# A change to a kernel

A Trainium2 kernel in raw Bass. Each change is traced through the code before it is run; then its result is given, and at the end why.

## The inputs

From the reference program:

~~~python
kernel_name = 'mk_prb_d4_jaxref_r8_e63c30'
~~~

The reference program's inputs, by name, type and shape:

~~~text
L0_attn_x: float32 [4, 1024, 128]
L0_attn_W: float32 [128, 128]
L0_attn_bias: float32 [128]
L0_ffn_W_r: float32 [128, 128]
L0_ffn_W_k: float32 [128, 128]
L0_ffn_W_v: float32 [128, 128]
L0_ffn_mu_r: float32 [128]
L0_ffn_mu_k: float32 [128]
L1_attn_qkv: float32 [128, 3, 16, 64]
L1_attn_out_w: float32 [16, 64, 128]
L1_attn_rpe_bias: float32 [16, 256]
L1_ffn_gate_w: float32 [128, 8]
L1_ffn_gate_b: float32 [8]
L1_ffn_w1: float32 [8, 128, 512]
L1_ffn_b1: float32 [8, 512]
L1_ffn_w2: float32 [8, 512, 128]
L1_ffn_b2: float32 [8, 128]
L1_ffn_ln_g: float32 [128]
L1_ffn_ln_b: float32 [128]
L2_attn_Wq: float32 [128, 128]
L2_attn_Wk: float32 [128, 128]
L2_attn_Wv: float32 [128, 128]
L2_attn_Wo: float32 [128, 128]
L2_ffn_router_w: float32 [128, 8]
L2_ffn_router_b: float32 [8]
L2_ffn_w1: float32 [8, 128, 512]
L2_ffn_b1: float32 [8, 512]
L2_ffn_w2: float32 [8, 512, 128]
L2_ffn_b2: float32 [8, 128]
L2_ffn_ow1: float32 [128, 512]
L2_ffn_ob1: float32 [512]
L2_ffn_ow2: float32 [512, 128]
L2_ffn_ob2: float32 [128]
L3_attn_conv_w: float32 [128, 1, 3]
L3_attn_maa_x: float32 [128]
L3_attn_maa_w: float32 [128]
L3_attn_maa_k: float32 [128]
L3_attn_maa_v: float32 [128]
L3_attn_maa_r: float32 [128]
L3_attn_maa_g: float32 [128]
L3_attn_maa_w1: float32 [128, 160]
L3_attn_maa_w2: float32 [5, 32, 128]
L3_attn_time_decay: float32 [128]
L3_attn_decay_w1: float32 [128, 64]
L3_attn_decay_w2: float32 [64, 128]
L3_attn_Wr: float32 [128, 128]
L3_attn_Wk: float32 [128, 128]
L3_attn_Wv: float32 [128, 128]
L3_attn_Wg: float32 [128, 128]
L3_attn_Wo: float32 [128, 128]
L3_attn_ln_w: float32 [128]
L3_attn_ln_b: float32 [128]
L3_attn_gate_w: float32 [128, 128]
L3_attn_gate_b: float32 [128]
L3_ffn_W_r: float32 [128, 128]
L3_ffn_W_k: float32 [128, 128]
L3_ffn_W_v: float32 [128, 128]
L3_ffn_mu_r: float32 [128]
L3_ffn_mu_k: float32 [128]
~~~

## The kernel

This version passes the check below. Parts that the changes do not touch are left out, as marked.

~~~python
import concourse.bass as bass
from concourse import mybir
from contextlib import ExitStack
import numpy as np
F32 = mybir.dt.float32
BF16 = mybir.dt.bfloat16
U32 = mybir.dt.uint32
I32 = mybir.dt.int32
ALU = mybir.AluOpType
ACT = mybir.ActivationFunctionType
AX = mybir.AxisListType
P = 128
B, T = 4, 1024
# ... lines 14 to 16 left out
CH = 512
# ... lines 18 to 23 left out
    def sb(self, name, shape, dt=F32):
        return self.ctx.enter_context(self.nc.sbuf_tensor(f"{self.tag}_{name}", shape, dt))
    def ps(self, name, shape=(P, CH), dt=F32):
        return self.ctx.enter_context(self.nc.psum_tensor(f"{self.tag}_{name}", list(shape), dt))
    def sem(self, name):
        s = self.nc.alloc_semaphore(f"{self.tag}_{name}")
        self.sems.append(s)
        return s
# ... lines 32 to 35 left out
def load_columns(sp, sem, dst, src, lo=0, hi=None):
    hi = hi or src.shape[1]
    cuts = list(range(lo, hi, 2048)) + [hi]
# ... lines 39 to 42 left out
    ph = Phase(nc, "init")
    loaded, made = ph.sem("loaded"), ph.sem("made")
    small_in, blank, scanned, filled, cut = (ph.sem(n) for n in ("smallin", "blank", "scanned", "filled", "cut"))
    K = P - 1
    H, S = 16, 256
# ... lines 48 to 84 left out
            dve.tensor_tensor_scan(t1[:, K:K + S], G["WA"][0:H, rpe[0]:rpe[0] + S], zero[:, 0:S], 0.0, ALU.add,
                                   ALU.add).then_inc(scanned, 1)
            dve.tensor_scalar(t2, dist, G["WA"][0:H, slopes[0]:slopes[0] + 1], None, ALU.mult).then_inc(cut, 1)
# ... lines 88 to 107 left out
    ph = Phase(nc, tag)
    X, XNT = G["X"], G["XNT"]
    stats = ph.sb("stats", [P, NT, 6])
    mean, half, sq, m2, var, sd, rstd = (ph.sb(n, [P, NT]) for n in ("mean", "half", "sq", "m2", "var", "sd", "rstd"))
# ... lines 112 to 146 left out
            def scaled(h):
                dve.wait_ge(rstd_done, h + 1)
                for c in range(h * H // CT, (h + 1) * H // CT):
                    for n in range(c * CT, (c + 1) * CT):
                        ins = scale(dve, n)
                    ins.then_inc(xn_dve, 1)
# ... lines 153 to 186 left out
    ph = Phase(nc, tag)
# ... lines 188 to 190 left out
    dx, xr, xk, sig, kr, k2, prod, delta = (ph.sb(n, [P, 2, CH]) for n in ("dx", "xr", "xk", "sig", "kr", "k2", "prod", "delta"))
# ... lines 192 to 199 left out
    dx_done, mixed, rk_done, sig_done, relu_done, k2_done, v_done, prod_done, delta_done, tr_done, x_done, wc_psum, wc_done = (
        ph.sem(n) for n in names)
# ... lines 202 to 206 left out
            def mix(c):
                s = c % 2
                dve.tensor_tensor(dx[:, s, :], tokens(c, 1), tokens(c, 0), ALU.subtract).then_inc(dx_done, 1)
                if c >= 2:
                    dve.wait_ge(rk_done, c - 1)
                dve.wait_ge(dx_done, c + 1)
                dve.scalar_tensor_tensor(xr[:, s, :], dx[:, s, :], mu_r, tokens(c, 0), ALU.mult, ALU.add)
                dve.scalar_tensor_tensor(xk[:, s, :], dx[:, s, :], mu_k, tokens(c, 0), ALU.mult, ALU.add).then_inc(mixed, 1)
# ... lines 215 to 227 left out
            def add(c):
                dve.wait_ge(tr_done, c + 1)
                rows = X[:, c * CT:(c + 1) * CT, :]
                dve.tensor_tensor(rows, rows, pst[c % NV][:, :].rearrange("p (k d) -> p k d", k=CT), ALU.add).then_inc(x_done, 1)
# ... lines 232 to 300 left out
def attention(nc, G, tag, wq_all, wk_all, wv_all, wo_all, tab, scale, w1, w2, trips, sp_extra, pool_extra, join=None):
    ph = Phase(nc, tag)
# ... lines 303 to 330 left out
    pA, pC = ([ph.ps(f"{n}{h}") for h in range(2)] for n in "AC")
    pair = ph.ps("B", (P, HG, CH))
# ... lines 333 to 336 left out
    pP = ph.ps("P")
# ... lines 338 to 341 left out
    t_ps, t_sb_a, t_sb_d, pv_ps, o_sb, y_ps, x_sb = (
        ph.sem(n) for n in ("tps", "tsba", "tsbd", "pvps", "osb", "yps", "xsb"))
# ... lines 344 to 717 left out
            def add(bank, p, j, hook):
                if p < 0:
                    return
                if join:
                    join["settled"](dve, hook)
                dve.wait_ge(y_ps, p * 2 + j + 1)
                b = p % B
                xv = groups(X[:, b * TT:(b + 1) * TT, :].rearrange("p (g k) d -> p g (k d)", g=4), j)
                dve.tensor_tensor(xv, xv, bank[:, :].rearrange("p (g t) -> p g t", g=2), ALU.add).then_inc(x_sb, 1)
# ... lines 727 to 765 left out
    ph = Phase(nc, "a2")
# ... lines 767 to 772 left out
    NS = 3
    mix = G["XR"][:, :, :].rearrange("p a b -> p (a b)").rearrange("p (i t c) -> p i t c", i=IT, t=TT)
# ... lines 775 to 809 left out
    e_ps, e_sb, weighed, o_sb, r_inv = (ph.sem(n) for n in ("eps", "esb", "weighed", "osb", "rinvs"))
# ... lines 811 to 814 left out
        half, first_n, without = (0, 0, OUT1) if n < MAXIMA else (1, MAXIMA, OUT0)
# ... lines 816 to 831 left out
    ring = {}
    def take(*use):
        ring[use] = len(ring)
    def take_pair(it, pair):
        for half in range(2):
# ... lines 837 to 1090 left out
    ph = Phase(nc, "a2o")
    X = G["X"]
    mix = G["XR"][:, :, :].rearrange("p a b -> p (a b)").rearrange("p (i t c) -> p i t c", i=4 * B, t=TT)
    rows = ph.sb("rows", [P, 2, CT, 4, 32])
    mT = ph.sb("mT", [P, 2, CH])
    pT = [ph.ps(f"T{i}") for i in range(2)]
    pY = [ph.ps(f"Y{i}") for i in range(2)]
    r_sb, t_ps, t_sb, y_ps, y_sb = (ph.sem(n) for n in ("rsb", "tps", "tsb", "yps", "ysb"))
# ... lines 1099 to 1146 left out
    ph = Phase(nc, "f1r")
    XNT, XR = G["XNT"], G["XR"]
    E, W, TL = 8, R["width"], R["tiles"]
# ... lines 1150 to 1152 left out
    io, lgt, mx, both, cum, tot, run, pos = (ph.sb(n, wide) for n in ("io", "lgt", "mx", "both", "cum", "tot", "run", "pos"))
# ... lines 1154 to 1160 left out
    count, first = ph.sb("count", [P, E]), ph.sb("first", [P, E])
# ... lines 1162 to 1165 left out
    pL, pC, pD, pE = (ph.ps(n) for n in ("L", "C", "D", "E"))
    const, own, bias_sb, bias_ps, lg_ps, both_sb, cnt_ps, dif_sb, ex_sb = (
        ph.sem(n) for n in ("const", "own", "biassb", "biasps", "lgps", "bothsb", "cntps", "difsb", "exsb"))
    ends_sb, ends_ps, past_sb, eid_ps, rows_out = (
        ph.sem(n) for n in ("endssb", "endsps", "pastsb", "eidps", "rowsout"))
# ... lines 1171 to 1275 left out
    ph = Phase(nc, "f1t")
    FC, NW = 4, 3
    W, TL = R["width"], R["tiles"]
# ... lines 1279 to 1288 left out
    pY = [ph.ps(f"Y{i}", (P, P)) for i in range(2)]
# ... lines 1290 to 1292 left out
    w_ok, b_ok, x_ps, x_sb, up, gelu, down, sum_sb, y_sb, spread_ps, spread_sb = (
        ph.sem(n) for n in ("wok", "bok", "xps", "xsb", "up", "gelu", "down", "sumsb", "ysb", "spreadps", "spreadsb"))
# ... lines 1295 to 1396 left out
def routing(nc, G, layer):
    W, TL = P + 1, 2 * NT + 8
    def sb(name, shape, dt):
        return layer.enter_context(nc.sbuf_tensor("f1" + name, shape, dt))
# ... lines 1401 to 1403 left out
    R["rows"] = nc.dram_tensor("f1_rows", [N, P], F32).ap()
# ... lines 1405 to 1407 left out
    R["ring_in"] = [nc.alloc_semaphore(f"f1_ringin{n}") for n in range(3)]
    R["sent"] = [nc.alloc_semaphore(f"f1_sent{n}") for n in range(3)]
    return R
def dispatch(R):
    ring, ring_in, sent = R["ring"], R["ring_in"], R["sent"]
# ... lines 1413 to 1425 left out
def collect(G, R, wts, join):
    def fetch(sp):
        G["in2_n"] = load_columns(sp, G["in2"], G["WB"], wts[1])
        join["load"](sp)
    def gather(pool, k):
        c, t = divmod(k, NT)
        place = bass.IndirectOffsetOnAxis(ap=R["slot"][:, c, t:t + 1], axis=0)
        if c == 0:
            pool.indirect_dma_start(out=R["acc"][:, t, :], out_offset=None, in_=R["outs"][:, :], in_offset=place)\
                .then_inc(R["gathered"], 16)
        else:
            if t == 0:
                pool.wait_ge(R["gathered"], 16 * NT)
            pool.indirect_dma_start(out=R["acc"][:, t, :], out_offset=None, in_=R["outs"][:, :], in_offset=place,
                                    compute_op=ALU.add).then_inc(R["joined"], 16)
    return fetch, gather
def moe_join(nc, G, rows, R, free):
# ... lines 1443 to 1450 left out
    mean, half, sq, m2, var, sd, rstd, shift = (carve(NT) for _ in range(8))
# ... lines 1452 to 1464 left out
    def vector(dve, step, x_sb, outputs):
# ... lines 1466 to 1491 left out
        if 0 <= pair < PAIRS and part == 2:
            xv = X[:, 2 * pair:2 * pair + 2, :]
# ... lines 1494 to 1517 left out
def front(nc, G, rw, rb, w1, b1, w2, b2, ow1, ob1, ow2, rows, buf, ybuf, wq, wk, wv, V9, qstack, kstack, scale, R):
    ph = Phase(nc, "f2")
    X, XNT, XR = G["X"], G["XNT"], G["XR"]
    E, FC, CAP = 8, 4, 160
    SL = E * CAP
    ST = SL // P
# ... lines 1524 to 1542 left out
        ph.sb(n, [P, NT]) for n in ("eid", "rank", "valid", "inval", "spare", "slot", "scf", "gaf", "tmp"))
# ... lines 1544 to 1547 left out
    pY = [ph.ps(f"Y{i}") for i in range(2)]
# ... lines 1549 to 1552 left out
        ph.sem(n) for n in ("biassb", "biasps", "lgps", "own", "onehot", "cntps", "slots"))
    o_up, o_relu, o_down, o_sum, o_add = (ph.sem(n) for n in ("oup", "orelu", "odown", "osum", "oadd"))
    v_ps, v_sb, j_ps, j_high, j_rest, j_mid, j_low = (
        ph.sem(n) for n in ("vps", "vsb", "jps", "jhigh", "jrest", "jmid", "jlow"))
    parts_out = [ph.sem(f"partsout{n}") for n in range(NP)]
    bt_ps, bt_sb, up, act_up, dve_up, down, act_down, yt_ps, yt_sb = (
        ph.sem(n) for n in ("btps", "btsb", "up", "actup", "dveup", "down", "actdown", "ytps", "ytsb"))
    SR = qstack.shape[1]
# ... lines 1561 to 1563 left out
    groups = [list(range(k, min(k + CT, ST))) for k in range(0, ST, CT)]
# ... lines 1565 to 1568 left out
    with nc.Block() as block:
        @block.sync
        def _(sp):
# ... lines 1572 to 1576 left out
            for j in range(1, JOBS, 2):
                b, s, _, place = job(j)
                stack = (qstack, kstack)[s]
                for a in range(3):
                    sp.wait_ge((j_high, j_mid, j_low)[a], j + 1)
                    for n, pair in enumerate(PAIRS):
                        if pair[s] == a:
                            dst = bass.AP(stack.tensor, (b * 16 * SR + n * 8) * T, [[SR * T, 16], [T, 8], [1, T]])
# ... lines 1585 to 1610 left out
        def _(pe):
# ... lines 1612 to 1702 left out
            def turn(n):
                group = groups[n]
# ... lines 1705 to 1725 left out
        def _(act):
# ... lines 1727 to 1738 left out
            def high(j):
                b, s, half, place = job(j)
# ... lines 1741 to 1743 left out
                act.activation(parts[:, place, 0, half * CH:(half + 1) * CH], pS[j % 2][:, :], ACT.Copy,
                               scale=(scale, 1.0)[s]).then_inc(j_high, 1)
# ... lines 1746 to 1770 left out
        def _(dve):
# ... lines 1772 to 1789 left out
            def split(j):
                b, s, half, place = job(j)
                cols = slice(half * CH, (half + 1) * CH)
# ... lines 1793 to 1871 left out
def wkv(nc, G, tag, w, mixer, spare, out):
    ph = Phase(nc, tag)
    X, XNT = G["X"], G["XNT"]
    HK = 8
    GN_EPS = 1e-5 * 64
    NS = B * HK
    spare = list(spare)
    def tile(name, pair=False):
# ... lines 1880 to 1892 stand in the diff
    pC = [ph.ps(f"C{i}") for i in range(2)]
    mw_r, mw_k, mw_v, mu_r, mu_k = mixer
    EARLY = 4
    SLOT = (0, 1, 2, 0, 0, 1, 2, 0)
    LAST_IN = (None, None, None, 0, 3, 1, 2, 4)
# ... lines 1898 to 1904 stand in the diff
        ph.sem(n) for n in ("ldx", "lmixed", "lrk", "lrelu", "lk2", "lsig", "lv", "ldelta", "ltr", "lx"))
    stored = ph.sem("stored")
# ... lines 1907 to 1934 stand in the diff
        return XNT[:, b, by + h * CH:by + (h + 1) * CH]
    with nc.Block() as block:
        @block.sync
        def _(sp):
            def store(c, n):
                sp.dma_start(rows_out[:, c * CT:(c + n) * CT, :], X[:, c * CT:(c + n) * CT, :]).then_inc(stored, 16)
            sp.wait_ge(l_x, EARLY)
            for b in range(2):
                sp.wait_ge(emptied["out"], 2 * b + 2)
# ... lines 1944 to 1949 left out
            sp.wait_ge(emptied["out"], 7)
            sp.wait_ge(l_x, 7)
            store(6, 1)
            sp.wait_ge(emptied["out"], 8)
            sp.wait_ge(l_x, 8)
            store(7, 1)
# ... lines 1956 to 2008 stand in the diff
                elif kind == "var":
                    pe.wait_ge(emptied["cen"], count)
                    ins = pe.matmul(out[:, :], w["mean8"], sq[:, cut], start=True, stop=True)
                else:
                    pe.wait_ge(gn_sb, b + 1)
                    for t in range(CT):
# ... lines 2015 to 2020 stand in the diff
                    pe.wait_ge(xv_sb, 2 * b + 2)
                if n >= 2:
                    pe.wait_ge(scanned, n - 1)
                else:
                    pe.wait_ge(l_x, EARLY)
                for cut in cuts:
                    ins = pe.matmul(pV[n % 2][:, cut], w["Wv8"][:, v * P:(v + 1) * P], xv[b % 2][:, cut], start=True, stop=True)
# ... lines 2028 to 2046 stand in the diff
                if LAST_IN[c] is not None:
                    pe.wait_ge(l_x, LAST_IN[c] + 1)
                if c >= EARLY:
                    pe.wait_ge(scanned, NS)
# ... lines 2051 to 2056 left out
            def turn(c):
                s = SLOT[c]
                pe.wait_ge(l_delta, c + 1)
                for t in range(CT):
# ... lines 2061 to 2090 stand in the diff
                for v in range(HK):
# ... lines 2092 to 2109 stand in the diff
            turn(4)
# ... lines 2111 to 2117 stand in the diff
        @block.scalar
# ... lines 2119 to 2137 stand in the diff
                        ins = act.copy(k[s][:, cut], src[:, :])
# ... lines 2139 to 2144 stand in the diff
                        ins = act.activation(sq[:, cut], src[:, :], ACT.Square)
                    else:
                        ins = act.activation(rs[:, cut], src[:, :], ACT.Ln, bias=eps[:, 0:1])
                    ins.then_inc(emptied[kind], 1)
            def decay(b):
                act.wait_ge(emptied["d2"], 2 * b + 2)
                act.activation(dec[b % 2][:, :], dec[b % 2][:, :], ACT.Exp, scale=-1.0).then_inc(dec_sb, 1)
            def deviation(b):
                act.wait_ge(emptied["var"], 2 * b + 2)
                act.activation(rs[:, :], rs[:, :], ACT.Exp, scale=-0.5).then_inc(rs_sb, 1)
            def shape(b):
                act.wait_ge(g1_sb, b + 1)
                act.activation(sq[:, :], yc[:, :], ACT.Identity, bias=w["ln_b"], scale=w["ln_w"]).then_inc(g2_sb, 1)
            def chunk(c):
                s = SLOT[c]
                act.wait_ge(l_rk, c + 1)
                if c == EARLY:
                    act.wait_ge(sum_sb, NS)
                act.activation(mkr[s], low[s], ACT.Relu).then_inc(l_relu, 1)
# ... lines 2164 to 2170 stand in the diff
            chunk(0)
# ... lines 2172 to 2205 stand in the diff
            chunk(5)
            evacuate("var", B - 1)
            deviation(B - 1)
# ... lines 2209 to 2212 left out
        def _(dve):
            def begin(b):
# ... lines 2215 to 2241 stand in the diff
                dve.wait_ge(rs_sb, b + 1)
                dve.wait_ge(yc_sb, 2 * b + 2)
                dve.tensor_tensor(yc[:, :], yc[:, :], rs[:, :], ALU.mult).then_inc(g1_sb, 1)
            def final(b):
                dve.wait_ge(g2_sb, b + 1)
                dve.wait_ge(emptied["g"], 2 * b + 2)
                dve.tensor_tensor(yg[:, :], sq[:, :], g[b % 2][:, :], ALU.mult).then_inc(gn_sb, 1)
# ... lines 2249 to 2256 left out
            dve.tensor_scalar(less[:, :], w["conv_w"][:, 1:2], -1.0, None, ALU.add).then_inc(consts, 1)
# ... lines 2258 to 2265 left out
            def weighed(c):
                s = SLOT[c]
                dve.wait_ge(l_v, c + 1)
                dve.wait_ge(l_sig, c + 1)
                if LAST_IN[c] is not None:
                    dve.wait_ge(l_tr, LAST_IN[c] + 1)
                dve.tensor_tensor(mdelta[s], msig[s], low[s], ALU.mult).then_inc(l_delta, 1)
            def collect(c):
                rows = X[:, c * CT:(c + 1) * CT, :]
                dve.wait_ge(l_tr, c + 1)
                if c == EARLY:
                    dve.wait_ge(emptied["out"], 2 * B - 2)
                dve.tensor_tensor(rows, rows, high[SLOT[c]].rearrange("p (k d) -> p k d", k=CT), ALU.add).then_inc(l_x, 1)
            dve.wait_ge(consts, 3)
            interpolate(0)
# ... lines 2281 to 2299 stand in the diff
                for v in range(HK):
                    n, s = b * HK + v, v % 2
                    dve.wait_ge(v_ps, n + 1)
                    if v == 0:
# ... lines 2304 to 2327 stand in the diff
            interpolate(5)
            interpolate(6)
            weighed(4)
            interpolate(7)
            collect(4)
            weighed(5)
# ... lines 2334 to 2344 left out
def pack(inputs):
    a = {k: np.asarray(v) for k, v in inputs.items()}
    cols, at = [[], [], []], {}
    def put(name, m, part=0):
        m = np.asarray(m)
        if m.shape[0] < P:
            m = np.concatenate([m, np.zeros((P - m.shape[0], m.shape[1]), m.dtype)], 0)
        at[name] = (part, sum(c.shape[1] for c in cols[part]), m.shape[1])
        cols[part].append(m)
# ... lines 2354 to 2373 left out
    put("rb", a["L2_ffn_router_b"].reshape(8, 1), 1)
    put("x1", a["L2_ffn_w1"].transpose(1, 0, 2).reshape(P, 4096), 1)
    put("xb1", a["L2_ffn_b1"].reshape(32, P).T, 1)
    put("x2", a["L2_ffn_w2"].reshape(32, P, P).transpose(1, 0, 2).reshape(P, 4096), 1)
    put("xb2", a["L2_ffn_b2"].T, 1)
    put("ow1", a["L2_ffn_ow1"], 1)
# ... lines 2380 to 2398 stand in the diff
    with ExitStack() as ctx:
        def sb(name, shape, dt=F32):
            return ctx.enter_context(nc.sbuf_tensor(name, shape, dt))
        G = dict(X=sb("X", [P, NT, P]), XNT=sb("XNT", [P, B, TP]), XR=sb("XR", [P, NT, P]),
                 WA=sb("WA", [P, max(wts[0].shape[1], wts[2].shape[1])]), ident=sb("ident", [P, P]),
                 tri=sb("tri", [P, P]), ones=sb("ones", [P, P]), eps=sb("eps", [P, 1]), x_dram=x)
# ... lines 2405 to 2407 left out
        def w(name, rows=P):
            part, lo, n = at[name]
            return (G["WA"], G["WB"], G["WA"])[part][0:rows, lo:lo + n]
        tab1 = nc.dram_tensor("tab1", [16, P - 1 + T], F32).ap()
        qstack = nc.dram_tensor("qstack", [B * 16, 54, T], BF16).ap()
        kstack = nc.dram_tensor("kstack", [B * 16, 54, T], BF16).ap()
# ... lines 2414 to 2434 left out
        if "2" in stages:
            buf = nc.dram_tensor("slots", [8 * 160 + N, P], F32).ap()
            ybuf = nc.dram_tensor("slot_out", [8 * 160 + 1, P], F32).ap()
            with nc.sbuf_tensor("V9", [P, 4 * B, 4, TT, 9], F32) as V9, nc.sbuf_tensor("f2place", [P, NT], U32) as place:
# ... lines 2439 to 2445 left out
        layernorm(nc, G, "n3", lambda sp: sp.wait_ge(in3, load_columns(sp, in3, G["WA"], wts[2])))
        if "3" in stages:
# ... lines 2448 to 2454 stand in the diff
            spare += [rows[:, lo:lo + T] for lo in range(0, NT * P, T)]
            wkv(nc, G, "a3", aw, tuple(w("L3" + n) for n in ("W_r", "W_k", "W_v", "mu_r", "mu_k")), spare, out)
# ... lines 2457 to 2468 left out
~~~

## The check

Each version is built for the chip and then run in the instruction-level simulator with its race detector on. The run must end, and the outputs must be finite and agree with the reference within bounds. A version can fail by a data race, a semaphore race, a deadlock, NaN or inf, wrong values, a read of memory that it has not written, or a refusal by the build. The simulator fills memory that was never written with NaN and refuses most reads of bytes that still belong to an earlier tile.

## Change 1, to the kernel above

~~~diff
--- before.py
+++ after.py
@@ -1880,13 +1880,14 @@
         if pair:
             return [tile(f"{name}{i}") for i in range(2)]
         return spare.pop() if spare else ph.sb(name, [P, T])
-    r, k, dec, g, gate, xv = (tile(n, True) for n in ("r", "k", "dec", "g", "gate", "xv"))
-    ca, dx, x5, t5a, xw, xk, xr, xg = (tile(n) for n in ("ca", "dx", "x5", "t5a", "xw", "xk", "xr", "xg"))
+    r, k, dec, g, gate, xv, dx = (tile(n, True) for n in ("r", "k", "dec", "g", "gate", "xv", "dx"))
+    ca, cc, x5, t5a, xw, xk, xr, xg = (tile(n) for n in ("ca", "cc", "x5", "t5a", "xw", "xk", "xr", "xg"))
     yg, yc, sq, rs = (tile(n) for n in ("yg", "yc", "sq", "rs"))
-    Sf, Sr = (tile(n, True) for n in ("Sf", "Sr"))
-    Ss = tile("Ss")
+    Sf = tile("Sf", True)
+    NR = 4
+    Sr = [tile(f"Sr{i}") for i in range(NR)]
     Sb = ph.sb("Sb", [P, 2, T + 1])
-    t5b, td = ph.sb("t5b", [32, T]), ph.sb("td", [64, T])
+    t5b, td = ph.sb("t5b", [64, CH]), ph.sb("td", [P, CH])
     eps, centre, less = ph.sb("geps", [P, 1]), ph.sb("centre", [P, P]), ph.sb("less", [P, 1])
     pV = kv = [ph.ps(f"V{i}", (P, T)) for i in range(2)]
     pY = ph.ps("Y", (P, T))
@@ -1898,7 +1899,7 @@
     mdx, mxr, mxk = (ph.sb(n, [P, 3, CH]) for n in ("mdx", "mxr", "mxk"))
     mkr = [Sf[0][:, 0:CH], Sf[0][:, CH:T], Sf[1][:, 0:CH]]
     mdelta = [Sr[0][:, 0:CH], Sr[0][:, CH:T], Sr[1][:, 0:CH]]
-    msig = [Sf[1][:, CH:T], Sr[1][:, CH:T], Ss[:, 0:CH]]
+    msig = [Sf[1][:, CH:T], Sr[1][:, CH:T], Sr[2][:, 0:CH]]
     low = [t[:, 0:CH] for t in (*pV, pY)]
     high = [t[:, CH:T] for t in (*pV, pY)]
     l_dx, l_mixed, l_rk, l_relu, l_k2, l_sig, l_v, l_delta, l_tr, l_x = (
@@ -1907,28 +1908,36 @@
     rows_out = out.rearrange("(n p) d -> p n d", p=P)
     consts, ca_sb, x5_sb, dec_sb, xv_sb, rs_sb, g1_sb, g2_sb, gn_sb, yg_sb = (
         ph.sem(n) for n in ("consts", "casb", "x5sb", "decsb", "xvsb", "rssb", "g1sb", "g2sb", "gnsb", "ygsb"))
-    dx1, dx2, xv1, ln_sb, de_sb, yc_sb = (ph.sem(n) for n in ("dx1", "dx2", "xv1", "lnsb", "desb", "ycsb"))
+    dx1, dx2, xm_sb, yc_sb = (ph.sem(n) for n in ("dx1", "dx2", "xmsb", "ycsb"))
     v_ps, kv_ps, scanned, sum_sb, sr_sb, y_ps, c_ps = (
         ph.sem(n) for n in ("vps", "kvps", "scanned", "sumsb", "srsb", "yps", "cps"))
     KINDS = ("t5a", "t5b", "gate", "m_w", "m_k", "d1", "m_v", "d2", "m_r", "k", "m_g", "r", "g", "cen", "var", "out")
     emptied = {kind: ph.sem("e" + kind.replace("_", "")) for kind in KINDS}
     cuts = (slice(0, CH), slice(CH, T))
     mixed = dict(w=xw, k=xk, r=xr, g=xg)
-    FIRST = ("t5a", "t5b", "gate", "m_w", "m_k", "d1", "m_v", "d2", "m_r", "k", "m_g", "r", "g")
-    NEXT = {0: ("t5a", "t5b", "gate"), 1: ("m_w",), 2: ("d1", "m_k"), 3: ("d2", "m_v"), 4: ("k", "m_r"), 5: ("r", "m_g"), 6: ("g",)}
-    LAST = {0: ("cen",), 1: ("var",), 6: ("out",)}
+    NEXT = {0: ((("t5a", 0),), (("t5a", 1),), (("t5b", 0),)),
+            1: ((("m_w", 0), ("m_v", 0)),),
+            2: ((("m_w", 1), ("m_v", 1)),),
+            3: ((("d1", 0),), (("m_k", 0), ("m_r", 0))),
+            4: ((("d2", 0), ("d2", 1)), (("m_k", 1), ("m_r", 1))),
+            5: ((("k", 0),), (("k", 1),), (("m_g", 0), ("m_g", 1))),
+            6: ((("r", 0),), (("r", 1),), (("gate", 0),), (("gate", 1),)),
+            7: ((("g", 0),), (("g", 1),))}
+    LAST = {2: ((("cen", 0),), (("cen", 1),)), 3: ((("var", 0),), (("var", 1),)), 7: ((("out", 0),), (("out", 1),))}
     def products(b, v):
-        after = [(kind, b + 1) for kind in NEXT.get(v, ()) if b + 1 < B]
-        front = [(kind, b - 1) for kind in LAST.get(v, ()) if b]
-        return after + front if v == 6 else front + after
-    ring = [(kind, 0, h) for kind in FIRST for h in range(2)]
+        after = [tuple((kind, b + 1, h) for kind, h in group) for group in NEXT[v]] if b + 1 < B else []
+        front = [tuple((kind, b - 1, h) for kind, h in group) for group in LAST.get(v, ())] if b else []
+        return after + front if v == 7 else front + after
+    ring = [(kind, 0, h) for v in range(HK) for group in NEXT[v] for kind, h in group]
     for b in range(B):
         for v in range(HK):
-            ring += [(kind, c, h) for kind, c in products(b, v) for h in range(2)]
+            ring += [key for group in products(b, v) for key in group]
     ring += [(kind, B - 1, h) for kind in ("cen", "var", "out") for h in range(2)]
     place = {key: n for n, key in enumerate(ring)}
     def bank(kind, b, h):
         return pC[place[kind, b, h] % 2]
+    def count_of(kind, b, h):
+        return b + 1 if kind in ("t5b", "d1") else 2 * b + h + 1
     def tokens(c, by):
         return XNT[:, c // 2, by + c % 2 * CH:by + (c % 2 + 1) * CH]
     def shifted(b, h, by):
@@ -1956,53 +1965,89 @@
             sp.wait_ge(stored, 16 * 6)
         @block.gpsimd
         def _(pool):
+            def conv(b, h):
+                cut, n = cuts[h], 2 * b + h + 1
+                pool.wait_ge(ca_sb, n)
+                pool.tensor_tensor(dx[b % 2][:, cut], dx[b % 2][:, cut], ca[:, cut], ALU.add).then_inc(dx1, 1)
+                pool.wait_ge(dx1, n)
+                pool.tensor_tensor(dx[b % 2][:, cut], dx[b % 2][:, cut], cc[:, cut], ALU.add).then_inc(dx2, 1)
+            def begin(b):
+                for h in range(2):
+                    cut, n = cuts[h], 2 * b + h + 1
+                    pool.wait_ge(xm_sb, n - 2)
+                    pool.tensor_tensor(x5[:, cut], x5[:, cut], shifted(b, h, 1), ALU.add).then_inc(x5_sb, 1)
+            def add_x(b):
+                for h in range(2):
+                    cut, n = cuts[h], 2 * b + h + 1
+                    pool.wait_ge(emptied["m_v"], n)
+                    pool.tensor_tensor(xv[b % 2][:, cut], xv[b % 2][:, cut], shifted(b, h, 1), ALU.add).then_inc(xv_sb, 1)
+            def scaled(b):
+                pool.wait_ge(rs_sb, b + 1)
+                pool.wait_ge(yc_sb, 2 * b + 2)
+                pool.tensor_tensor(yc[:, :], yc[:, :], rs[:, :], ALU.mult).then_inc(g1_sb, 1)
+            def final(b):
+                pool.wait_ge(g2_sb, b + 1)
+                pool.wait_ge(emptied["g"], 2 * b + 2)
+                pool.tensor_tensor(yg[:, :], sq[:, :], g[b % 2][:, :], ALU.mult).then_inc(gn_sb, 1)
             pool.memset(eps[:, :], GN_EPS)
             pool.memset(Sb[:, :, T:T + 1], 0.0).then_inc(consts, 1)
+            pool.wait_ge(l_mixed, EARLY)
+            conv(1, 0)
+            conv(1, 1)
+            begin(1)
             for b in range(B):
                 for v in range(HK):
-                    n, s = b * HK + v, v % 2
+                    n, s, q = b * HK + v, v % 2, v % NR
                     if v == 0:
                         pool.wait_ge(emptied["r"], 2 * b + 2)
-                    if n >= 2:
-                        pool.wait_ge(y_ps, n - 1)
+                    if n >= NR:
+                        pool.wait_ge(y_ps, (n - NR) // 2 + 1)
                     pool.wait_ge(scanned, n + 1)
-                    if n:
-                        pool.wait_ge(sr_sb, n)
-                    pool.tensor_tensor(Ss[:, :], Sf[s][:, :], Sb[:, s, 1:T + 1], ALU.add).then_inc(sum_sb, 1)
+                    pool.tensor_tensor(Sr[q][:, :], Sf[s][:, :], Sb[:, s, 1:T + 1], ALU.add).then_inc(sum_sb, 1)
                     pool.wait_ge(sum_sb, n + 1)
-                    pool.tensor_tensor(Sr[s][:, :], Ss[:, :], r[b % 2][:, :], ALU.mult).then_inc(sr_sb, 1)
+                    pool.tensor_tensor(Sr[q][:, :], Sr[q][:, :], r[b % 2][:, :], ALU.mult).then_inc(sr_sb, 1)
+                    if v in (0, 1) and b + 2 < B:
+                        conv(b + 2, v)
+                    if v == 2 and b + 1 < B:
+                        add_x(b + 1)
+                    if v == 3 and b:
+                        scaled(b - 1)
+                    if v == 4 and b + 2 < B:
+                        begin(b + 2)
+                    if v == 5 and b:
+                        final(b - 1)
         @block.tensor
         def _(pe):
-            def product(kind, b, h):
+            def free(kind, b, h):
                 n = place[kind, b, h]
-                out, cut, count = pC[n % 2], cuts[h], 2 * b + h + 1
                 if n >= 2:
                     before = ring[n - 2]
-                    pe.wait_ge(emptied[before[0]], 2 * before[1] + before[2] + 1)
-                if kind in ("t5a", "t5b", "gate"):
+                    pe.wait_ge(emptied[before[0]], count_of(*before))
+            def product(kind, b, h):
+                out, cut, count = bank(kind, b, h), cuts[h], 2 * b + h + 1
+                free(kind, b, h)
+                if kind == "t5a":
                     pe.wait_ge(x5_sb, count)
-                    if kind == "t5a":
-                        ins = pe.matmul(out[:, :], w["maa_w1"][:, 0:P], x5[:, cut], start=True, stop=True)
-                    elif kind == "t5b":
-                        ins = pe.matmul(out[0:32, :], w["maa_w1"][:, P:P + 32], x5[:, cut], start=True, stop=True)
-                    else:
-                        ins = pe.matmul(out[:, :], w["gate_w"], dx[:, cut], start=True, stop=True)
-                elif kind == "m_g":
-                    pe.wait_ge(emptied["t5b"], count)
-                    ins = pe.matmul(out[:, :], w["maa_w2e"], t5b[:, cut], start=True, stop=True)
-                elif kind in ("m_w", "m_k", "m_v", "m_r"):
-                    f = "wkvr".index(kind[2])
-                    pe.wait_ge(emptied["t5a"], count)
-                    ins = pe.matmul(out[:, :], w["maa_w2"][:, f * P:(f + 1) * P], t5a[:, cut], start=True, stop=True)
-                elif kind == "d2":
-                    pe.wait_ge(emptied["d1"], count)
-                    ins = pe.matmul(out[:, :], w["decay_w2"][0:64, :], td[:, cut], start=True, stop=True)
-                elif kind in ("d1", "k", "r", "g"):
-                    name, weights, rows = {"d1": ("w", "decay_w1", 64), "k": ("k", "Wk", P), "r": ("r", "Wr", P),
-                                           "g": ("g", "Wg", P)}[kind]
-                    pe.wait_ge(emptied["m_" + name], count)
-                    pe.matmul(out[0:rows, :], w[weights], shifted(b, h, 1), start=True, stop=False)
-                    ins = pe.matmul(out[0:rows, :], w[weights], mixed[name][:, cut], start=False, stop=True)
+                    ins = pe.matmul(out[:, :], w["maa_w1"][:, 0:P], x5[:, cut], start=True, stop=True)
+                elif kind == "t5b":
+                    pe.wait_ge(x5_sb, 2 * b + 2)
+                    for half in range(2):
+                        ins = pe.matmul(out[32 * half:32 * half + 32, :], w["maa_w1"][:, P:P + 32], x5[:, cuts[half]],
+                                        start=True, stop=True)
+                elif kind == "gate":
+                    pe.wait_ge(dx2, count)
+                    ins = pe.matmul(out[:, :], w["gate_w"], dx[b % 2][:, cut], start=True, stop=True)
+                elif kind == "d1":
+                    pe.wait_ge(emptied["m_w"], 2 * b + 2)
+                    for half in range(2):
+                        pe.matmul(out[64 * half:64 * half + 64, :], w["decay_w1"], shifted(b, half, 1), start=True, stop=False)
+                    for half in range(2):
+                        ins = pe.matmul(out[64 * half:64 * half + 64, :], w["decay_w1"], xw[:, cuts[half]], start=False,
+                                        stop=True)
+                elif kind in ("k", "r", "g"):
+                    pe.wait_ge(emptied["m_" + kind], count)
+                    pe.matmul(out[:, :], w["W" + kind], shifted(b, h, 1), start=True, stop=False)
+                    ins = pe.matmul(out[:, :], w["W" + kind], mixed[kind][:, cut], start=False, stop=True)
                 elif kind == "cen":
                     pe.wait_ge(yg_sb, b + 1)
                     ins = pe.matmul(out[:, :], centre[:, :], yg[:, cut], start=True, stop=True)
@@ -2015,6 +2060,30 @@
                         lo = h * CH + t * P
                         ins = pe.matmul(out[:, t * P:(t + 1) * P], yg[:, lo:lo + P], w["Wo"], start=True, stop=True)
                 ins.then_inc(c_ps, 1)
+            def side_by_side(group):
+                for key in group:
+                    free(*key)
+                for kind, b, h in group:
+                    out, cut = bank(kind, b, h), cuts[h]
+                    if kind == "d2":
+                        pe.wait_ge(emptied["d1"], b + 1)
+                        rows = slice(64 * h, 64 * h + 64)
+                        pe.matmul(out[:, :], w["decay_w2"][rows, :], td[rows, :], start=True, stop=True).then_inc(c_ps, 1)
+                    elif kind == "m_g":
+                        pe.wait_ge(emptied["t5b"], b + 1)
+                        rows = slice(32 * h, 32 * h + 32)
+                        pe.matmul(out[:, :], w["maa_w2e"][rows, :], t5b[rows, :], start=True, stop=True).then_inc(c_ps, 1)
+                    else:
+                        pe.wait_ge(emptied["t5a"], 2 * b + h + 1)
+                        f = "wkvr".index(kind[2])
+                        rows = slice(32 * f, 32 * f + 32)
+                        pe.matmul(out[:, :], w["maa_w2"][rows, :], t5a[rows, cut], start=True, stop=True).then_inc(c_ps, 1)
+            def step(groups):
+                for group in groups:
+                    if len(group) == 1:
+                        product(*group[0])
+                    else:
+                        side_by_side(group)
             def values(n):
                 b, v = divmod(n, HK)
                 if v == 0:
@@ -2028,19 +2097,20 @@
                 ins.then_inc(v_ps, 1)
             def add(n):
                 b, v = divmod(n, HK)
-                pe.wait_ge(sr_sb, n + 1)
+                pe.wait_ge(sr_sb, n + 2)
                 if v == 0:
                     if b:
                         pe.wait_ge(yg_sb, b)
                     else:
                         pe.wait_ge(l_x, 3)
                 for cut in cuts:
-                    ins = pe.matmul(pY[:, cut], w["pick"][:, v * P:(v + 1) * P], Sr[v % 2][:, cut], start=(v == 0),
-                                    stop=(v == HK - 1), skip_group_check=True)
+                    for u in (v, v + 1):
+                        cols, sub = 32 * (u % 2 + 2 * (u // 4)), u // 2 % 2
+                        ins = pe.matmul(pY[cols:cols + 32, cut], w["pick"][:, 32 * sub:32 * sub + 32], Sr[u % NR][:, cut],
+                                        start=(sub == 0), stop=(sub == 1), skip_group_check=True)
                 ins.then_inc(y_ps, 1)
-            def both(kind, b):
-                for h in range(2):
-                    product(kind, b, h)
+            def early(v):
+                step([tuple((kind, 0, h) for kind, h in group) for group in NEXT[v]])
             def first(c):
                 s = SLOT[c]
                 pe.wait_ge(l_mixed, c + 1)
@@ -2061,30 +2131,25 @@
                     ins = pe.transpose(high[s][:, t * P:(t + 1) * P], mdelta[s][:, t * P:(t + 1) * P], G["ident"][:, :])
                 ins.then_inc(l_tr, 1)
             first(0)
-            both("t5a", 0)
+            early(0)
             first(1)
-            both("t5b", 0)
             second(0)
-            both("gate", 0)
-            both("m_w", 0)
+            early(1)
             first(2)
-            both("m_k", 0)
+            early(2)
             turn(0)
             second(1)
-            both("d1", 0)
-            both("m_v", 0)
+            early(3)
             turn(1)
             second(2)
-            both("d2", 0)
+            early(4)
             first(3)
-            both("m_r", 0)
             turn(2)
-            both("k", 0)
+            early(5)
             second(3)
-            both("m_g", 0)
+            early(6)
             turn(3)
-            both("r", 0)
-            both("g", 0)
+            early(7)
             pe.wait_ge(consts, 3)
             values(0)
             for b in range(B):
@@ -2092,18 +2157,16 @@
                     n = b * HK + v
                     if n + 1 < NS:
                         values(n + 1)
-                    if v == 0 and b:
-                        add(n - 1)
-                    for kind, c in products(b, v):
-                        for h in range(2):
-                            product(kind, c, h)
-                    if v:
-                        add(n - 1)
-            add(NS - 1)
-            both("cen", B - 1)
+                    step(products(b, v))
+                    if n and v % 2 == 0:
+                        add(n - 2)
+            add(NS - 2)
+            product("cen", B - 1, 0)
+            product("cen", B - 1, 1)
             first(4)
             first(5)
-            both("var", B - 1)
+            product("var", B - 1, 0)
+            product("var", B - 1, 1)
             second(4)
             first(6)
             second(5)
@@ -2111,7 +2174,8 @@
             first(7)
             second(6)
             turn(5)
-            both("out", B - 1)
+            product("out", B - 1, 0)
+            product("out", B - 1, 1)
             turn(6)
             second(7)
             turn(7)
@@ -2119,19 +2183,32 @@
         def _(act):
             def begin(b):
                 for h in range(2):
-                    act.activation(ca[:, cuts[h]], shifted(b, h, 0), ACT.Identity, scale=w["conv_w"][:, 0:1]).then_inc(ca_sb, 1)
+                    cut = cuts[h]
+                    if b == 0:
+                        act.activation(ca[:, cut], shifted(b, h, 0), ACT.Identity, scale=w["conv_w"][:, 0:1]).then_inc(ca_sb, 1)
+                    else:
+                        act.wait_ge(dx2, 2 * b - 1 + h)
+                        if b >= 2:
+                            act.wait_ge(emptied["m_g"], 2 * b - 3 + h)
+                        act.activation(ca[:, cut], shifted(b, h, 0), ACT.Identity, scale=w["conv_w"][:, 0:1])
+                        act.activation(cc[:, cut], shifted(b, h, 2), ACT.Identity, scale=w["conv_w"][:, 2:3])
+                        act.activation(dx[b % 2][:, cut], shifted(b, h, 1), ACT.Identity, scale=less[:, 0:1]).then_inc(ca_sb, 1)
+            def weigh_dx(b):
+                for h in range(2):
+                    act.wait_ge(dx2, 2 * b + h + 1)
+                    act.activation(x5[:, cuts[h]], dx[b % 2][:, cuts[h]], ACT.Identity, scale=w["maa_x"]).then_inc(xm_sb, 1)
             def evacuate(kind, b):
-                for h in range(2):
+                for h in range(1 if kind in ("t5b", "d1") else 2):
                     src, cut, s = bank(kind, b, h), cuts[h], b % 2
                     act.wait_ge(c_ps, place[kind, b, h] + 1)
                     if kind == "t5a":
                         ins = act.activation(t5a[:, cut], src[:, :], ACT.Tanh)
                     elif kind == "t5b":
-                        ins = act.activation(t5b[:, cut], src[0:32, :], ACT.Tanh)
+                        ins = act.activation(t5b[:, :], src[0:64, :], ACT.Tanh)
                     elif kind == "gate":
                         ins = act.activation(gate[s][:, cut], src[:, :], ACT.Sigmoid, bias=w["gate_b"])
                     elif kind == "d1":
-                        ins = act.activation(td[:, cut], src[0:64, :], ACT.Tanh)
+                        ins = act.activation(td[:, :], src[:, :], ACT.Tanh)
                     elif kind == "d2":
                         ins = act.activation(dec[s][:, cut], src[:, :], ACT.Exp, bias=w["time_decay"])
                     elif kind == "k":
@@ -2139,6 +2216,8 @@
                     elif kind == "r":
                         ins = act.copy(r[s][:, cut], src[:, :])
                     elif kind == "g":
+                        if b >= 2:
+                            act.wait_ge(gn_sb, b - 1)
                         ins = act.activation(g[s][:, cut], src[:, :], ACT.Silu)
                     elif kind == "cen":
                         act.copy(yc[:, cut], src[:, :]).then_inc(yc_sb, 1)
@@ -2164,7 +2243,7 @@
                 act.wait_ge(l_relu, c + 1)
                 act.activation(mkr[s], mkr[s], ACT.Square).then_inc(l_k2, 1)
                 if c == EARLY + 1:
-                    act.wait_ge(y_ps, NS)
+                    act.wait_ge(y_ps, NS // 2)
                 act.activation(msig[s], high[s], ACT.Sigmoid).then_inc(l_sig, 1)
             act.wait_ge(consts, 3)
             begin(0)
@@ -2172,34 +2251,39 @@
             evacuate("t5a", 0)
             evacuate("t5b", 0)
             chunk(1)
-            evacuate("gate", 0)
             chunk(2)
             evacuate("d1", 0)
             evacuate("d2", 0)
             decay(0)
             chunk(3)
+            begin(1)
             evacuate("k", 0)
             evacuate("r", 0)
+            evacuate("gate", 0)
             evacuate("g", 0)
+            weigh_dx(1)
             for b in range(B):
+                if b + 2 < B:
+                    begin(b + 2)
                 if b + 1 < B:
-                    begin(b + 1)
+                    for kind in ("t5a", "t5b"):
+                        evacuate(kind, b + 1)
                 if b:
                     evacuate("cen", b - 1)
-                if b + 1 < B:
-                    for kind in ("t5a", "t5b", "gate"):
-                        evacuate(kind, b + 1)
-                if b:
                     evacuate("var", b - 1)
                     deviation(b - 1)
                 if b + 1 < B:
                     evacuate("d1", b + 1)
+                    evacuate("d2", b + 1)
+                    decay(b + 1)
+                if b + 2 < B:
+                    weigh_dx(b + 2)
+                if b + 1 < B:
+                    evacuate("k", b + 1)
                 if b:
                     shape(b - 1)
                 if b + 1 < B:
-                    evacuate("d2", b + 1)
-                    decay(b + 1)
-                    for kind in ("k", "r", "g"):
+                    for kind in ("r", "gate", "g"):
                         evacuate(kind, b + 1)
             evacuate("cen", B - 1)
             chunk(4)
@@ -2215,27 +2299,26 @@
                 for h in range(2):
                     cut, n = cuts[h], 2 * b + h + 1
                     dve.wait_ge(ca_sb, n)
-                    dve.scalar_tensor_tensor(dx[:, cut], shifted(b, h, 1), less[:, 0:1], ca[:, cut], ALU.mult,
+                    dve.scalar_tensor_tensor(dx[0][:, cut], shifted(b, h, 1), less[:, 0:1], ca[:, cut], ALU.mult,
                                              ALU.add).then_inc(dx1, 1)
                     dve.wait_ge(dx1, n)
-                    dve.scalar_tensor_tensor(dx[:, cut], shifted(b, h, 2), w["conv_w"][:, 2:3], dx[:, cut], ALU.mult,
+                    dve.scalar_tensor_tensor(dx[0][:, cut], shifted(b, h, 2), w["conv_w"][:, 2:3], dx[0][:, cut], ALU.mult,
                                              ALU.add).then_inc(dx2, 1)
                     dve.wait_ge(dx2, n)
-                    dve.scalar_tensor_tensor(x5[:, cut], dx[:, cut], w["maa_x"], shifted(b, h, 1), ALU.mult,
+                    dve.scalar_tensor_tensor(x5[:, cut], dx[0][:, cut], w["maa_x"], shifted(b, h, 1), ALU.mult,
                                              ALU.add).then_inc(x5_sb, 1)
-            def mix(name, b):
-                kind = "m_" + name
-                for h in range(2):
-                    cut, n = cuts[h], 2 * b + h + 1
-                    dst = xv[b % 2] if name == "v" else mixed[name]
-                    dve.wait_ge(c_ps, place[kind, b, h] + 1)
-                    dve.scalar_tensor_tensor(dst[:, cut], bank(kind, b, h)[:, :], w["maa_" + name], dx[:, cut], ALU.add,
-                                             ALU.mult).then_inc(emptied[kind], 1)
-                    if name == "v":
-                        dve.wait_ge(emptied[kind], n)
-                        dve.tensor_tensor(dst[:, cut], dst[:, cut], shifted(b, h, 1), ALU.add).then_inc(xv_sb, 1)
+            def mix(name, b, h):
+                kind, cut = "m_" + name, cuts[h]
+                dst = xv[b % 2] if name == "v" else mixed[name]
+                dve.wait_ge(c_ps, place[kind, b, h] + 1)
+                dve.scalar_tensor_tensor(dst[:, cut], bank(kind, b, h)[:, :], w["maa_" + name], dx[b % 2][:, cut], ALU.add,
+                                         ALU.mult).then_inc(emptied[kind], 1)
+            def add_x(b, h):
+                dst, cut = xv[b % 2], cuts[h]
+                dve.wait_ge(emptied["m_v"], 2 * b + h + 1)
+                dve.tensor_tensor(dst[:, cut], dst[:, cut], shifted(b, h, 1), ALU.add).then_inc(xv_sb, 1)
             def gated(b):
-                dve.wait_ge(y_ps, (b + 1) * HK)
+                dve.wait_ge(y_ps, (b + 1) * HK // 2)
                 dve.wait_ge(emptied["gate"], 2 * b + 2)
                 dve.tensor_tensor(yg[:, :], pY[:, :], gate[b % 2][:, :], ALU.mult).then_inc(yg_sb, 1)
             def scaled(b):
@@ -2281,19 +2364,26 @@
             begin(0)
             interpolate(1)
             interpolate(2)
-            mix("w", 0)
+            mix("w", 0, 0)
+            mix("v", 0, 0)
             weighed(0)
-            mix("k", 0)
-            weighed(1)
+            mix("w", 0, 1)
+            mix("v", 0, 1)
             collect(0)
             interpolate(3)
-            mix("v", 0)
+            weighed(1)
+            mix("k", 0, 0)
+            mix("r", 0, 0)
+            add_x(0, 0)
+            add_x(0, 1)
+            collect(1)
             weighed(2)
-            collect(1)
-            mix("r", 0)
+            mix("k", 0, 1)
+            mix("r", 0, 1)
             collect(2)
+            mix("g", 0, 0)
+            mix("g", 0, 1)
             weighed(3)
-            mix("g", 0)
             collect(3)
             dve.wait_ge(l_x, EARLY)
             for b in range(B):
@@ -2304,24 +2394,25 @@
                         dve.wait_ge(emptied["k"], 2 * b + 2)
                         dve.wait_ge(dec_sb, b + 1)
                     dve.tensor_tensor(kv[s][:, :], pV[s][:, :], k[b % 2][:, :], ALU.mult).then_inc(kv_ps, 1)
+                    if b and v == 1:
+                        gated(b - 1)
                     if n >= 2:
                         dve.wait_ge(sum_sb, n - 1)
                     dve.wait_ge(kv_ps, n + 1)
                     dve.tensor_tensor_scan(Sf[s][:, :], dec[b % 2][:, :], kv[s][:, :], 0.0, ALU.mult, ALU.add)
                     dve.tensor_tensor_scan(Sb[:, s, T - 1::-1], kv[s][:, ::-1], dec[b % 2][:, ::-1], 0.0,
                                            ALU.add, ALU.mult).then_inc(scanned, 1)
-                    if v == 0:
-                        if b:
-                            gated(b - 1)
-                        if b + 1 < B:
-                            begin(b + 1)
-                    if b and v == 2:
-                        scaled(b - 1)
-                    if b and v == 3:
-                        final(b - 1)
-                    if 1 <= v <= 5 and b + 1 < B:
-                        mix("wkvrg"[v - 1], b + 1)
-                    if b and v == 6:
+                    if b + 1 < B:
+                        if v in (1, 2):
+                            mix("w", b + 1, v - 1)
+                            mix("v", b + 1, v - 1)
+                        if v in (3, 4):
+                            mix("k", b + 1, v - 3)
+                            mix("r", b + 1, v - 3)
+                        if v == 5:
+                            mix("g", b + 1, 0)
+                            mix("g", b + 1, 1)
+                    if b and v == 7:
                         output(b - 1)
             gated(B - 1)
             interpolate(4)
@@ -2380,19 +2471,28 @@
     put("ob1", a["L2_ffn_ob1"].reshape(4, P).T, 1)
     put("ow2", a["L2_ffn_ow2"].reshape(4, P, P).transpose(1, 0, 2).reshape(P, 512), 1)
     put("Aconv_w", a["L3_attn_conv_w"].reshape(P, 3), 2)
-    for name in ("maa_x", "maa_w", "maa_k", "maa_v", "maa_r", "maa_g", "time_decay", "ln_w", "ln_b", "gate_b"):
+    for name in ("maa_x", "maa_w", "maa_k", "maa_v", "maa_r", "maa_g", "time_decay"):
         put("A" + name, a["L3_attn_" + name].reshape(P, 1), 2)
+    order = [0] * P
+    for h in range(16):
+        for v in range(8):
+            order[32 * (v % 2 + 2 * (v // 4)) + 16 * (v // 2 % 2) + h] = 8 * h + v
+    for name in ("ln_w", "ln_b", "gate_b"):
+        put("A" + name, a["L3_attn_" + name][order].reshape(P, 1), 2)
     put("Amaa_w1", a["L3_attn_maa_w1"], 2)
     w2 = a["L3_attn_maa_w2"]
-    put("Amaa_w2", np.concatenate([np.concatenate([w2[f] if g == f else np.zeros_like(w2[f]) for g in range(4)], 0)
-                                   for f in range(4)], 1), 2)
-    put("Amaa_w2e", w2[4], 2)
-    for name in ("decay_w1", "decay_w2", "Wr", "Wk", "Wg", "Wo", "gate_w"):
+    put("Amaa_w2", w2[0:4].reshape(P, P), 2)
+    put("Amaa_w2e", np.concatenate([w2[4], w2[4]], 0), 2)
+    for name in ("decay_w1", "Wr", "Wk"):
         put("A" + name, a["L3_attn_" + name], 2)
+    put("Adecay_w2", np.concatenate([a["L3_attn_decay_w2"]] * 2, 0), 2)
+    for name in ("Wg", "gate_w"):
+        put("A" + name, a["L3_attn_" + name][:, order], 2)
+    put("AWo", a["L3_attn_Wo"][order], 2)
     put("AWv8", np.repeat(a["L3_attn_Wv"].reshape(P, 16, 8).transpose(0, 2, 1), 8, axis=2).reshape(P, 1024), 2)
-    put("Amean8", np.kron(np.eye(16), np.full((8, 8), 1 / 8)).astype(np.float32), 2)
-    put("Apick", np.concatenate([np.kron(np.eye(16), np.ones((8, 1)) * (np.arange(8) == v)[None]) for v in range(8)],
-                                1).astype(np.float32), 2)
+    put("Amean8", np.kron(np.eye(16), np.full((8, 8), 1 / 8)).astype(np.float32)[order][:, order], 2)
+    heads = np.kron(np.eye(16), np.ones((8, 1))).astype(np.float32)
+    put("Apick", np.concatenate([heads, np.zeros_like(heads), np.zeros_like(heads), heads], 1), 2)
     rows = np.stack([a["L1_ffn_ln_g"], a["L1_ffn_ln_b"], a["L2_ffn_ob2"]])
     return [np.ascontiguousarray(np.concatenate(c, 1)) for c in cols] + [np.ascontiguousarray(rows)], at
 def build(nc, x, wts, rows, out, at, stages="0f1g23h"):
@@ -2448,7 +2548,7 @@
             names = ("conv_w maa_x maa_w maa_k maa_v maa_r maa_g time_decay ln_w ln_b gate_b maa_w1 maa_w2 decay_w1 decay_w2 "
                      "Wr Wk Wg Wo gate_w Wv8 mean8 pick").split()
             aw = {n: w("A" + n) for n in names}
-            aw["maa_w2e"] = w("Amaa_w2e", 32)
+            aw["maa_w2e"] = w("Amaa_w2e", 64)
             free = wts[2].shape[1]
             spare = [G["WA"][:, lo:lo + T] for lo in range(free, G["WA"].shape[1] - T + 1, T)]
             rows = G["XR"][:, :, :].rearrange("p n d -> p (n d)")
~~~

### Trace

1. Hunks in order.
 - Tiles: `dx` becomes a pair, `cc` is added, `Ss` goes, `Sr` becomes four tiles. `t5b` is [64, CH] and `td` is [P, CH]. `msig[2]` moves to `Sr[2]`.
 - Semaphores: `xv1`, `lnsb`, `desb` go; `xm_sb` comes.
 - `NEXT`/`LAST`, `products`, `ring` and `count_of` are rebuilt as groups.
 - Pool: gains `conv`, `begin`, `add_x`, `scaled`, `final` and a four-deep `Sr` loop.
 - PE: `free`, `side_by_side`, `step`, paired `add`, new prologue.
 - ACT: `begin` writes `ca`, `cc`, `dx`; `weigh_dx`; new order.
 - DVE: half-wise `mix`, `gated` at v=1, `output` at v=7.
 - `pack`: channel `order`, compact `maa_w2`, doubled `maa_w2e`/`decay_w2`, 64-column `pick`.

2. Ring against issue order. `early(v)` issues t5a0, t5a1, t5b, m_w0, m_v0, m_w1, m_v1, d1, m_k0, m_r0, d2_0, d2_1, m_k1, m_r1, k0, k1, m_g0, m_g1, r0, r1, gate0, gate1, g0, g1. That is 24 keys, the order in which `ring` is filled. In the loop both come from `products(b, v)`. t5b and d1 each take one place and one `c_ps` increment, and `evacuate` runs one trip for them, so `count_of` = b+1 is right.

3. Can `side_by_side` deadlock on its own pair? Both `free` calls come first. m_w0 waits for t5a1 and m_v0 for t5b; neither is in the pair. m_k0 waits for var1 (or m_v1 in the prologue and in trip b=0) and m_r0 for d1, drained by ACT. m_g0, m_g1 wait for k0, k1. The pair lands in different `pC` banks, as the Trainium skill's PSUM page demands of different row tiles.

4. Prologue walk.
 - PE `early(2)` needs m_w0, m_v0 emptied; DVE does these before `weighed(0)`.
 - `early(3)` needs m_w1, m_v1, which precede `collect(0)`; ACT reaches d1 after `chunk(2)`, fed by `first(2)`.
 - `turn(1)` needs `weighed(1)`, which needs `second(1)`, issued earlier.
 - `early(4)` needs `mix("k",0,0)` and `mix("r",0,0)`, next after `weighed(1)`.
 - `early(5)` needs k evacuated after `chunk(3)` and `begin(1)`; `first(3)` is already issued.
 - `early(6)` needs `mix("g")`, after `collect(2)`, which needs `turn(2)`, issued.

 No cycle appears.

5. Shared counters: can Pool raise `dx1`, `dx2` before DVE's batch 0 finishes? `pool.wait_ge(l_mixed, EARLY)` needs `interpolate(3)`, which DVE issues after `begin(0)`, on a strict FIFO. `ca_sb` 3 and 4 come from ACT after `dx2` 1 and 2. `x5_sb` goes 1, 2 on DVE, then 3 on Pool after `xm_sb` 1, which follows `dx2` 3. `xv_sb` 3 needs `emptied["m_v"]` 3, behind DVE's own `add_x` instructions. For b=2, `n - 2` = 3 matches the third `weigh_dx` increment.

6. Reuse of `ca`, `cc`, `dx`. `begin(2)` h=0 waits `dx2` 3 (= `conv(1,0)`) and `emptied["m_g"]` 1. The other reader of `dx[0]` is the gate matmul; ACT has already run `evacuate("gate", 0)`. For b=3 the waits are `dx2` 5 and `m_g` 3, and gate(1) was evacuated one iteration before. `weigh_dx(1)` reads on ACT ahead of `begin(2)`, whose `ca_sb` 5 leads through `conv(2, 0)` to the `dx2` 5 that `begin(3)` waits for. `x5` is overwritten only after ACT has evacuated t5a and t5b, its PE readers. Closed.

7. Middle trip b=1.
 - PE v=0 issues t5a(2), t5b(2), then `add(6)`, which needs `sr_sb` 8.
 - DVE v=1 runs `gated(0)` on `y_ps` 4, exactly that add.
 - PE v=2 runs cen(0) on `yg_sb` 1, then m_w1/m_v1 once ACT drains cen.
 - PE v=3 runs var(0); Pool v=3 `scaled(0)` waits for `deviation(0)`, which follows it.
 - Pool v=4 `begin(3)` waits for `weigh_dx(3)`, after d2(2), issued at PE v=4 ahead of that trip's add.
 - Pool v=5 `final(0)` waits for `shape(0)`, after k(2), issued at PE v=5. PE v=5 needs only scans through v=3 and DVE's v=4 mixes.
 - PE v=6 `add` needs `sr_sb` 14, raised before `final`.
 - PE v=7 runs g(2), then out(0) on `gn_sb` 1; DVE `output(0)` follows.

 Pool's delays never hold something their own condition needs.

8. `Sr` ring. n=4 waits `y_ps` 1 (`add(0)`, issued at PE n=2), n=5 also 1, n=6 waits 2, n=31 waits 14. `add(n)` waits `sr_sb` n+2, so both tiles are ready. With `Ss` gone the old `sr_sb` wait protects nothing; the in-place multiply waits `sum_sb`. `Sf`, `Sb` reuse is held by `dve.wait_ge(sum_sb, n - 1)`. The prologue users of `Sr[0..2]` finish before `l_x` 4, ahead of the first scan. In the tail `y_ps` NS // 2 = 16 equals the sixteen adds.

9. `yg`, `sq`, `g`. `gated(b)` follows `output(b-1)` on DVE, so the out matmuls have read `yg`. ACT rewrites `sq` at cen(b) only after PE passed out(b-1), which waited `gn_sb`. `g(2)` reuses slot 0 behind `gn_sb` 1, which is `final(0)`. `final(3)` and `scaled(3)` stay on DVE, with `rs_sb` 4 and `g2_sb` 4.

10. Accumulation in `pY`. v=0,1 open quadrants 0 and 1 (`sub` 0), v=2,3 close them, v=4..7 do quadrants 2 and 3. The skill's PSUM page says `first_mm` clears bits per bank × written quadrant, so groups in different quadrants are independent. d1 interleaves two 64-row groups in one bank: quadrants 0-1 and 2-3, also disjoint. t5b uses quadrants 0 and 1. The d1 calls carry no `skip_group_check`; how groups are counted is not printed, which leaves some doubt.

11. Values. `pick` gives `heads` in columns 0-15 for `sub` 0 and 48-63 for `sub` 1, so value v of head h lands on row 32*(v%2+2*(v//4))+16*(v//2%2)+h, as `order` states. `ln_w`, `ln_b`, `gate_b`, `Wg`, `gate_w`, `Wo` and both axes of `mean8` are permuted; `k`, `r` and decay rightly are not. `conv` gives (w1−1)x + w0·x₋ + w2·x₊, the old `dx`.

12. Operands. `maa_w2[rows]` and `t5a[rows]` share partitions 32f, up to 96; `pY[96:128]` is a column tile. The skill's tensor-engine page allows tile positions 0/32/64/96. `maa_w2e` is fetched with 64 rows and `decay_w2` with 128, both packed. Pool's new operands are all SBUF.

13. Space. Three tiles are added (12 KiB), the two small buffers shrink by 4 KiB, and `pack` frees 1344 columns, some of which may return as spare. The total cannot be formed from the printed lines.

14. No fault was found. The riskiest new access is ACT's rewrite of `dx[b % 2]` in `begin(b)`, closed by `act.wait_ge(emptied["m_g"], 2 * b - 3 + h)` plus ACT's own earlier gate evacuation. What remains open is an objection to d1's interleaved groups, partition 96 or space. The forecast is a pass.

Verdict before the run: it passes the check (chance of passing: 69 in 100).

### Result

The version passed the check. It also gave the right result on a Trainium2 chip.

## Why change 1 passed

A near version failed with a data race:

~~~text
RaceCondition: Single-core race (core 0)
WRITE(WA) without proper synchronization with prior op READ(WA) which is DVE instruction #3914, but this WRITE is only synchronized with DVE instructions through #3912.
Prior Instruction I-35846 : DVE TensorTensor wait:S[a3_egate]>=2 out=[dt.float32@a3_yg_set:[[1024, 128], [1, 1024]]] in=[dt.float32@a3_Y_set:[[1024, 128], [1, 1024]], dt.float32@WA_set+7983:[[13229, 128], [1, 1024]]] op=AluOpType.mult  update:S[a3_ygsb]++1
[cut]
~~~

From that version to this one:

~~~diff
--- before.py
+++ after.py
@@ -1917,10 +1917,10 @@
     mixed = dict(w=xw, k=xk, r=xr, g=xg)
     NEXT = {0: ((("t5a", 0),), (("t5a", 1),), (("t5b", 0),)),
-            1: ((("gate", 0),), (("gate", 1),), (("m_w", 0), ("m_v", 0))),
+            1: ((("m_w", 0), ("m_v", 0)),),
             2: ((("m_w", 1), ("m_v", 1)),),
             3: ((("d1", 0),), (("m_k", 0), ("m_r", 0))),
             4: ((("d2", 0), ("d2", 1)), (("m_k", 1), ("m_r", 1))),
             5: ((("k", 0),), (("k", 1),), (("m_g", 0), ("m_g", 1))),
-            6: ((("r", 0),), (("r", 1),)),
+            6: ((("r", 0),), (("r", 1),), (("gate", 0),), (("gate", 1),)),
             7: ((("g", 0),), (("g", 1),))}
     LAST = {2: ((("cen", 0),), (("cen", 1),)), 3: ((("var", 0),), (("var", 1),)), 7: ((("out", 0),), (("out", 1),))}
@@ -2217,4 +2217,6 @@
                         ins = act.copy(r[s][:, cut], src[:, :])
                     elif kind == "g":
+                        if b >= 2:
+                            act.wait_ge(gn_sb, b - 1)
                         ins = act.activation(g[s][:, cut], src[:, :], ACT.Silu)
                     elif kind == "cen":
@@ -2250,5 +2252,4 @@
             evacuate("t5b", 0)
             chunk(1)
-            evacuate("gate", 0)
             chunk(2)
             evacuate("d1", 0)
@@ -2259,4 +2260,5 @@
             evacuate("k", 0)
             evacuate("r", 0)
+            evacuate("gate", 0)
             evacuate("g", 0)
             weigh_dx(1)
@@ -2265,5 +2267,5 @@
                     begin(b + 2)
                 if b + 1 < B:
-                    for kind in ("t5a", "t5b", "gate"):
+                    for kind in ("t5a", "t5b"):
                         evacuate(kind, b + 1)
                 if b:
@@ -2282,6 +2284,6 @@
                     shape(b - 1)
                 if b + 1 < B:
-                    evacuate("r", b + 1)
-                    evacuate("g", b + 1)
+                    for kind in ("r", "gate", "g"):
+                        evacuate(kind, b + 1)
             evacuate("cen", B - 1)
             chunk(4)
~~~

The easiest break is the reuse of `gate`, a pair indexed `b % 2`. In batch b, ACT's `evacuate("gate", b + 1)` rewrites the slot that DVE's `gated(b - 1)` reads at v=1.

Here `NEXT[6]` makes gate at v=6. PE has by then issued `cen` at v=2 behind `pe.wait_ge(yg_sb, b + 1)`. ACT drains `evacuate("cen", b - 1)` before its `("r", "gate", "g")` loop, so every gate write from trip b=1 on follows the `yg_sb` increment of that read; earlier ones have no read before them.

The near version had gate in `NEXT[1]` and `("t5a", "t5b", "gate")` evacuated ahead of cen. Its message names the read: a3_yg written from a3_Y and WA, waiting `S[a3_egate]>=2`, updating a3_ygsb. That is `gated(0)`, and the WA operand is its gate slot. The message cuts off the writer, but the next write of that slot in the code is `evacuate("gate", 2)`, in trip b=1.

The kernel before the change was covered because cen preceded gate on both PE and ACT. The deciding rule is the message's: a write must be ordered after the earlier read of the same bytes. The code supplies that order.

The trace in hindsight. The forecast was right, but partly on incomplete reasons: no step asks who still reads the old `gate` slot when it is rewritten. Step 6 uses the gate evacuation only to protect `dx`, and step 9 covers `yg`, `sq` and `g`. Step 7 does place cen(0) at v=2 on `yg_sb` 1, the fact needed.

Step 7 is false at "needs only scans through v=3": at PE v=5 of b=1, n=13, `values(14)` waits `scanned` 13, so scans through v=4. No deadlock follows.

The pass settles step 10's doubt about d1's groups, step 13's space, and step 14's partition 96. Step 13 reached no total, since the lines that would give it are not printed.

To carry over. When products are moved in a software-pipelined schedule with two-slot tiles, find for each moved evacuation the last reader of the slot two batches back, and the wait on the writer's path that follows that read.
